# A change to a kernel

A Trainium2 kernel in raw Bass. Each change is traced through the code before it is run; then its result is given, and at the end why.

## The inputs

From the reference program:

~~~python
kernel_name = 'mk_gnn_resnorm_d2_gnn_r64_e0b596'
~~~

The reference program's inputs, by name, type and shape:

~~~text
x: float32 [100000, 32]
src: int32 [25000]
dst: int32 [25000]
edge_attr_16: float32 [25000, 16]
L0_gnn_drone_feat: float32 [64, 16]
L0_gnn_node_W: float32 [64, 32]
L0_gnn_node_b: float32 [64]
L0_gnn_drone_W: float32 [64, 16]
L0_gnn_drone_b: float32 [64]
L0_gnn_convW0: float32 [256, 64]
L0_gnn_att_src0: float32 [4, 64]
L0_gnn_att_dst0: float32 [4, 64]
L0_gnn_convb0: float32 [64]
L0_gnn_ln_g0: float32 [64]
L0_gnn_ln_b0: float32 [64]
L0_gnn_convW1: float32 [256, 64]
L0_gnn_att_src1: float32 [4, 64]
L0_gnn_att_dst1: float32 [4, 64]
L0_gnn_convb1: float32 [64]
L0_gnn_ln_g1: float32 [64]
L0_gnn_ln_b1: float32 [64]
L0_gnn_out_W: float32 [32, 64]
L0_gnn_out_b: float32 [32]
L1_gnn_W_bond: float32 [16, 1024]
L1_gnn_b_bond: float32 [1024]
L1_gnn_W_ih: float32 [96, 32]
L1_gnn_W_hh: float32 [96, 32]
L1_gnn_b_ih: float32 [96]
L1_gnn_b_hh: float32 [96]
~~~

## The kernel

This version passes the check below. Parts that the changes do not touch are left out, as marked.

~~~python
import numpy as np
import concourse.bass as bass
from concourse import mybir
from contextlib import ExitStack
F32 = mybir.dt.float32
I32 = mybir.dt.int32
ALU = mybir.AluOpType
ACT = mybir.ActivationFunctionType
AX = mybir.AxisListType
P = 128
N_NODES, N_EDGES = 100000, 25000
XF, HF, HEADS, BONDF, STEPS = 32, 64, 4, 16, 4
# ... lines 13 to 57 left out
def build(nc, x, src, dst, attr, consts, weights, prep, bondw, sel, out):
    ctx = ExitStack()
    with ctx:
# ... lines 61 to 89 left out
        ps = ctx.enter_context(nc.psum_tensor("ps", [P, 8, 512], F32))
# ... lines 91 to 112 left out
        def barrier(eng, who, clear=()):
            ends[who] += 1
            eng.drain().then_inc(phase_ended, 1)
            if who == "sp":
# ... lines 117 to 119 left out
                eng.sem_inc(phase_begins, 1)
# ... lines 121 to 141 left out
        flags_ready = sem("flags_ready")
        dense_done = sem("dense_done")
        rows_ready = sem("rows_ready")
        put_h1, put_x1, got_x1 = (sem(n) for n in ("put_h1", "put_x1", "got_x1"))
        out_done = sem("out_done")
        agg_stored, put_out = sem("agg_stored"), sem("put_out")
        prep_pe, prep_dve = sem("prep_pe"), sem("prep_dve")
        sentinel_ready = sem("sentinel_ready")
        fl, fl_pe = sem("fl"), sem("fl_pe")
        tl_d, tl_p = sem("tl_d"), sem("tl_p")
        sx, sx_act = sem("sx"), sem("sx_act")
        sc = sem("sc")
        pw = r1[:, 0:V_END]
        dsel = l12[0:16, 0:1536]
        fill = alpha[:, 0:128]
        pos_fill = alpha[:, 128:128 + NP // P].bitcast(I32)
        def prep_sp(sp):
            sp.dma_start(kc[:], consts).then_inc(ld, 16)
            sp.dma_start(wt[:], weights).then_inc(ld, 16)
            sp.dma_start(pw, prep).then_inc(ld, 16)
            sp.dma_start(dsel, sel).then_inc(ld, 16)
            sp.dma_start(src_t, src.rearrange("(p t) -> p t", t=T)).then_inc(ld_keys, 16)
            sp.dma_start(dst_t, dst.rearrange("(p t) -> p t", t=T)).then_inc(ld_keys, 16)
            sp.dma_start(pay_s[:, :, 2:PAY], attr.rearrange("(p t) c -> p t c", t=T)).then_inc(ld_pay, 16)
            sp.wait_ge(sentinel_ready, 3)
            for r in (0, EP + 1):
                sp.dma_start(sort_d[r:r + 1, :], fill[0:1, 0:2].bitcast(I32)).then_inc(init_dram, 16)
                sp.dma_start(sort_s[r:r + 1, :], fill[0:1, 0:PAY]).then_inc(init_dram, 16)
            sp.dma_start(pos_tab[0:NP, :].rearrange("(p n) c -> p (n c)", p=P), pos_fill).then_inc(init_dram, 16)
            sp.dma_start(agg_tab[EP:EP + P, :], fill[:, 64:64 + XF]).then_inc(init_dram, 16)
            sp.wait_ge(init_dram, 16 * 6)
        def prep_dve_(dve):
            v = nc.vector
            v.memset(fill[:, 0:64].bitcast(I32), SENTINEL).then_inc(sentinel_ready, 1)
            v.memset(fill[:, 64:128], 0.0).then_inc(sentinel_ready, 1)
            v.memset(pos_fill, EP).then_inc(sentinel_ready, 1)
            v.memset(dcol(D_EPS), EPS)
            dve.wait_ge(ld, 64)
            dve.wait_ge(prep_pe, 1)
            v.tensor_tensor(dcol(D_C0), ps[:, 0, 0:1], col(C_NODEB), ALU.add).then_inc(prep_dve, 1)
            dve.wait_ge(prep_dve, 1)
            v.tensor_tensor(dcol(D_C0), dcol(D_C0), col(C_DRONEB), ALU.add)
            for l in range(2):
                v.tensor_single_scalar(dv[:, D_WC[l]:D_WC[l] + P], ps[:, 1 + l, 0:P], 1.0 / HEADS, ALU.mult)
                v.tensor_copy(dv[:, D_RS[l]:D_RS[l] + 24], ps[:, 1 + l, 128:152])
                v.tensor_copy(dv[:, D_RD[l]:D_RD[l] + 24], ps[:, 1 + l, 152:176])
                v.tensor_copy(dcol(D_BC[l]), ps[:, 1 + l, 176:177])
            v.tensor_copy(dv[:, D_OA:D_OA + 2 * P], ps[:, 3, 0:2 * P])
            v.tensor_copy(dcol(D_OBC), ps[:, 3, 256:257])
            v.tensor_tensor(dcol(D_BR), col(C_BIHR), col(C_BHHR), ALU.add)
            v.tensor_tensor(dcol(D_BZ), col(C_BIHZ), col(C_BHHZ), ALU.add).then_inc(prep_dve, 1)
            dve.wait_ge(prep_dve, 2)
            v.tensor_single_scalar(dcol(D_NBZ), dcol(D_BZ), -1.0, ALU.mult)
        def prep_pe_(pe):
            mm = nc.tensor.matmul
            pe.wait_ge(ld, 64)
            mm(ps[:, 0, 0:1], pw[:, V_DW:V_DW + P], pw[:, V_DF:V_DF + 1], start=True, stop=True)
            for l in range(2):
                wh = [pw[:, V_WH[l] + h * P:V_WH[l] + (h + 1) * P] for h in range(HEADS)]
                for h in range(HEADS):
                    mm(ps[:, 1 + l, 0:P], wh[h], k(K_C64), start=h == 0, stop=h == HEADS - 1)
                for h in range(HEADS):
                    mm(ps[:, 1 + l, 128:152], wh[h], pw[:, V_AS[l] + 24 * h:V_AS[l] + 24 * h + 24],
                       start=h == 0, stop=h == HEADS - 1)
                for h in range(HEADS):
                    mm(ps[:, 1 + l, 152:176], wh[h], pw[:, V_AD1[l] + 24 * h:V_AD1[l] + 24 * h + 24],
                       start=h == 0, stop=False)
                    mm(ps[:, 1 + l, 152:176], wh[h], pw[:, V_AD2[l] + 24 * h:V_AD2[l] + 24 * h + 24],
                       start=False, stop=h == HEADS - 1)
                mm(ps[:, 1 + l, 176:177], k(K_C64), col(C_CONVB[l]), start=True, stop=True)
            mm(ps[:, 3, 0:P], pw[:, V_OA:V_OA + P], k(K_C32), start=True, stop=True)
            mm(ps[:, 3, P:2 * P], pw[:, V_OB:V_OB + P], k(K_C32), start=True, stop=True)
            mm(ps[:, 3, 256:257], k(K_C32), col(C_OUTB), start=True, stop=True).then_inc(prep_pe, 1)
        src_t, dst_t = r3[:, 0:T].bitcast(I32), r3[:, T:2 * T].bitcast(I32)
        pay_d = r3[:, 2 * T:4 * T].bitcast(I32).rearrange("p (t c) -> p t c", c=2)
        pay_s = nst[:].rearrange("p (t c) -> p t c", c=PAY)
        pay_si = nst[:].bitcast(I32).rearrange("p (t c) -> p t c", c=PAY)
        digit_i, digit, rank = (r3[:, (4 + i) * T:(5 + i) * T] for i in range(3))
        digit_i = digit_i.bitcast(I32)
        hist, start, junk, ones_b = (r3[:, 8 * T + 512 * i:8 * T + 512 * (i + 1)] for i in range(4))
# ... lines 222 to 227 stand in the diff
            ins.then_inc(s_dv, 1)
            n_dv[0] += 1
            dve.wait_ge(s_dv, n_dv[0])
        def sort_start(dve):
            v = nc.vector
            v.memset(ones_b[:], 1.0)
            dve.wait_ge(ld_keys, 32)
            v.tensor_copy(pay_d[:, :, 0], src_t)
            v.tensor_copy(pay_d[:, :, 1], dst_t)
            v.tensor_copy(pay_si[:, :, 0], src_t)
            v.tensor_copy(pay_si[:, :, 1], dst_t)
        def sort_digits(dve, i):
            v, bins = nc.vector, BINS[i]
            key = (dst_t, src_t, pay_d[:, :, 1], pay_si[:, :, 0])[i]
            if i == 2:
                dve.wait_ge(ld_tmp_d, 16)
            if i == 3:
                dve.wait_ge(ld_tmp_s, 16)
            if i < 2:
                chain_dv(dve, v.tensor_single_scalar(digit_i, key, 255, ALU.bitwise_and))
            else:
                chain_dv(dve, v.tensor_single_scalar(digit_i, key, 8, ALU.logical_shift_right))
            v.tensor_copy(digit, digit_i)
            chain_dv(dve, v.memset(hist[:, 0:bins], 0.0))
        def sort_count(dve, i, base, pair, slot):
            v, bins = nc.vector, BINS[i]
            for u in range(CE // SLOTS):
                e = pair * CE + (slot * (CE // SLOTS) + u - 6 * i * CE)
                v.scalar_tensor_tensor(out=hist[:, 0:bins], in0=k(K_IOTA, bins), scalar=digit[:, bass.ds(e, 1)],
                                       in1=hist[:, 0:bins], op0=ALU.is_equal, op1=ALU.add).then_inc(s_dv, 1)
                dve.wait_ge(s_dv, e + (base + 1))
        def sort_starts(dve, i):
            v, bins = nc.vector, BINS[i]
            v.tensor_copy(start[:, 0:bins], hist[:, 0:bins]).then_inc(s_hist, 1)
            dve.wait_ge(s_pref, i + 1)
            chain_dv(dve, v.tensor_tensor_scan(junk[:, 0:bins], ones_b[:, 0:bins], ps[:, 5, 0:bins], 0.0,
                                               ALU.mult, ALU.add))
            chain_dv(dve, v.tensor_tensor(junk[:, 0:bins], junk[:, 0:bins], ps[:, 5, 0:bins], ALU.subtract))
            chain_dv(dve, v.tensor_tensor(start[:, 0:bins], junk[:, 0:bins], ps[:, 4, 0:bins], ALU.add))
            dve.sem_inc(s_pref_used, 1)
        def sort_rank(dve, i, base, pair, slot):
            v, bins = nc.vector, BINS[i]
            for u in range(*((0, 4) if slot % 2 == 0 else (4, 7))):
                e = pair * RE + (slot // 2 * 7 + u - (6 * i + COUNT_PAIRS) * RE)
                d = digit[:, bass.ds(e, 1)]
                v.scalar_tensor_tensor(out=junk[:, 0:bins], in0=k(K_IOTA, bins), scalar=d,
                                       in1=start[:, 0:bins], op0=ALU.is_equal, op1=ALU.mult,
                                       accum_out=rank[:, bass.ds(e, 1)]).then_inc(s_dv, 1)
                dve.wait_ge(s_dv, e * 2 + (base + 1))
                v.scalar_tensor_tensor(out=start[:, 0:bins], in0=k(K_IOTA, bins), scalar=d,
                                       in1=start[:, 0:bins], op0=ALU.is_equal,
                                       op1=ALU.add).then_inc(s_dv, 1)
                dve.wait_ge(s_dv, e * 2 + (base + 2))
        def sort_dve(dve):
            sort_start(dve)
            for i in range(4):
                b0, b1, b2 = 12 * i, 12 * i + 2 * COUNT_PAIRS, 12 * i + 12
                sort_digits(dve, i)
                base = n_dv[0]
                dense_dve(dve, b0, b1, lambda pair, slot: sort_count(dve, i, base, pair, slot))
                n_dv[0] += T
                sort_starts(dve, i)
                base = n_dv[0]
                dense_dve(dve, b1, b2, lambda pair, slot: sort_rank(dve, i, base, pair, slot))
                n_dv[0] += 2 * T
                nc.vector.tensor_single_scalar(rank_i[i], rank, float(i // 2), ALU.add)\
                    .then_inc(rank_ready, 1)
            dense_dve(dve, 48, DB)
        def sort_pe(pe):
            mm = nc.tensor.matmul
# ... lines 298 to 303 stand in the diff
                dense_pe(pe, 12 * i + 2 * COUNT_PAIRS, 12 * i + 12)
            dense_pe(pe, 48, DB)
        dense_sems = phase_sems("dn", "x0 x1 tr xt hm h z zc sq v sd rs rt re r tn rl hn t1 t1e free xtr xe st")
        dn = dense_sems[0:2]
        (dn_tr, dn_xt, dn_hm, dn_h, dn_z, dn_zc, dn_sq, dn_v, dn_sd, dn_rs, dn_rt, dn_re, dn_r, dn_tn, dn_rl,
         dn_hn, dn_t1, dn_t1e, dn_free, dn_xtr, dn_xe, dn_st) = dense_sems[2:]
        phase_over(dense_sems)
        off = [0]
        def lay(region, n):
            off[0] += n
            return region[:, off[0] - n:off[0]]
        xr, xt_b = [lay(r2, 512) for _ in range(2)], [lay(r2, 512) for _ in range(2)]
        hb, h1b, zc, sq, tn = ([lay(r2, 1024) for _ in range(2)] for _ in range(5))
        h1o = [stage[:, s * 1024:(s + 1) * 1024] for s in range(2)]
        x1o = [stage[:, 2048 + s * 512:2560 + s * 512] for s in range(2)]
        rst = [stage[:, 3072 + s * 16:3088 + s * 16] for s in range(2)]
        rtt = [stage[0:16, 3104 + s * P:3104 + (s + 1) * P] for s in range(2)]
        x_blk = x.rearrange("(b p n) f -> b p (n f)", p=P, n=16)
        h1_blk = h1_tab[0:NP, :].rearrange("(b p n) f -> b p (n f)", p=P, n=16)
        x1_blk = x1_tab[0:NP, :].rearrange("(b p n) f -> b p (n f)", p=P, n=16)
        out_blk = out[0:NP, :].rearrange("(b p n) f -> b p (n f)", p=P, n=16)
        def blk(ap, b):
            return ap[bass.ds(b, 1)].rearrange("o p f -> (o p) f")
        def pairs(eng, first, n, body):
            if n - first > 1:
                with eng.Fori(first // 2, n // 2) as i:
                    body(2 * i, i, 2)
            if n % 2:
                body(n - 1, n // 2, 1)
        def two(s, lo):
            return ps[:, 4 * s + 2 * lo:4 * s + 2 * lo + 2, :]
        def wide(ap):
            return ap.rearrange("p (k c) -> p k c", k=2)
        def dense_sp(sp, first, n):
            def load(b, s):
                sp.dma_start(xr[s], blk(x_blk, b)).then_inc(dn[s], 16)
            def store(b, s):
                sp.wait_ge(dn_t1e, b + s + 3)
                sp.dma_start(blk(h1_blk, b + s), h1o[s]).then_inc(dn_st, 16)
                sp.wait_ge(dn_xe, b + s + 3)
                sp.dma_start(blk(x1_blk, b + s), x1o[s]).then_inc(dn_st, 16)
                sp.wait_ge(dn_st, 32 * b + 32 * s + 32)
                sp.sem_inc(dn_free, 1)
            if first == 0:
                sp.sem_inc(dn_free, 2)
            load(first, 0)
            load(first + 1, 1)
            with sp.Fori(first // 2, n // 2 - 1) as i:
                sp.wait_ge(dn_tr, 2 * i + 2)
                load(2 * i + 2, 0)
                load(2 * i + 3, 1)
                store(2 * i, 0)
                store(2 * i, 1)
            if n % 2:
                sp.wait_ge(dn_tr, n - 1)
                load(n - 1, 0)
            b = n // 2 * 2 - 2
            store(b, 0)
            store(b, 1)
            if n % 2:
                store(n - 1, 0)
        def dense_pe(pe, first, n):
            mm, tr = nc.tensor.matmul, nc.tensor.transpose
            def body(b, i, ns):
                def stats(kk, units):
                    for s in range(ns):
                        pe.wait_ge(dn_sq, 6 * i + ns * kk + s + 1)
                        for j in range(units):
                            c, w = (j % 4 * P + j // 4 * 512, 2) if units == 8 else (j * P, 4)
                            at_ = 4 * (j % 4) + 2 * (j // 4) if units == 8 else 4 * j
                            m = mm(ps[:, 4 * s + 2, at_:at_ + w], sq[s][:, c:c + P],
                                   k(K_J2 if w == 2 else K_J4, w), start=True, stop=True)
                        m.then_inc(dn_v, 1)
                    for s in range(ns):
                        pe.wait_ge(dn_rs, 6 * i + ns * kk + s + 1)
                        tr(ps[0:16, 4 * s + 2, P:2 * P], rst[s], ident).then_inc(dn_rt, 1)
                    for s in range(ns):
                        pe.wait_ge(dn_re, 6 * i + ns * kk + s + 1)
                        for j in range(units):
                            if units == 8:
                                w0 = (4 * (j % 4) + 2 * (j // 4)) * 64
                                o = ps[:, 4 * s + 2 + j // 4, j % 4 * P:(j % 4 + 1) * P]
                            else:
                                w0 = 1024 + j * P
                                o = ps[:, 4 * s + 3, j * P:(j + 1) * P]
                            m = mm(o, dsel[:, w0:w0 + P], rtt[s], start=True, stop=True)
                        m.then_inc(dn_r, 1)
                for s in range(ns):
                    pe.wait_ge(dn[s], 16 * i + 16)
                    pe.wait_ge(dn_xe, b + s + 1)
                    for j in range(4):
                        t = tr(ps[:, 4 * s, j * P:(j + 1) * P], xr[s][:, j * P:(j + 1) * P], ident)
                    t.then_inc(dn_tr, 1)
                for s in range(ns):
                    pe.wait_ge(dn_xt, b + s + 1)
                    for h in range(2):
                        m = mm(ps[:, 4 * s + 2 + h, :], wt[:, (W_H0A, W_H0B)[h]:(W_H0A, W_H0B)[h] + P],
                               xt_b[s], start=True, stop=True)
                    m.then_inc(dn_hm, 1)
                for l in range(2):
                    for s in range(ns):
                        if l == 0:
                            pe.wait_ge(dn_h, b + s + 1)
                        else:
                            pe.wait_ge(dn_hn, 4 * i + s + 1)
                        for h in range(2):
                            m = mm(ps[:, 4 * s + h, :], dv[:, D_WC[l]:D_WC[l] + P],
                                   (hb, h1b)[l][s][:, h * 512:(h + 1) * 512], start=True, stop=True)
                        m.then_inc(dn_z, 1)
                    if l == 1:
                        for s in range(ns):
                            for j in range(8):
                                t = tr(ps[:, 4 * s + 2 + j // 4, j % 4 * P:(j % 4 + 1) * P],
                                       h1b[s][:, j * P:(j + 1) * P], ident)
                            t.then_inc(dn_t1, 1)
                        for s in range(ns):
                            pe.wait_ge(dn_t1e, b + s + 3)
                    stats(l, 8)
                for s in range(ns):
                    pe.wait_ge(dn_hn, 4 * i + ns + s + 1)
                    mm(ps[:, 4 * s, :], k(K_C32), xt_b[s], start=True, stop=False)
                    mm(ps[:, 4 * s, :], dv[:, D_OA:D_OA + P], hb[s][:, 0:512], start=False, stop=False)
                    mm(ps[:, 4 * s, :], dv[:, D_OB:D_OB + P], hb[s][:, 512:1024], start=False,
                       stop=True).then_inc(dn_z, 1)
                stats(2, 4)
                for s in range(ns):
                    pe.wait_ge(dn_tn, 6 * i + 2 * ns + s + 1)
                    for j in range(4):
                        t = tr(ps[:, 4 * s + 1, j * P:(j + 1) * P], tn[s][:, j * P:(j + 1) * P], ident)
                    t.then_inc(dn_xtr, 1)
            pairs(pe, first, n, body)
        def dense_act(act, first, n):
            a = nc.scalar.activation
            def body(b, i, ns):
                def stats(kk):
                    for s in range(ns):
                        act.wait_ge(dn_v, 6 * i + ns * kk + s + 1)
                        a(rst[s], ps[:, 4 * s + 2, 0:16], ACT.Sqrt, bias=dcol(D_EPS)).then_inc(dn_sd, 1)
                    for s in range(ns):
                        act.wait_ge(dn_rt, 6 * i + ns * kk + s + 1)
                        a(rtt[s], ps[0:16, 4 * s + 2, P:2 * P], ACT.Identity).then_inc(dn_re, 1)
                for s in range(ns):
                    act.wait_ge(dn_tr, b + s + 1)
                    a(xt_b[s], ps[:, 4 * s, :], ACT.Identity).then_inc(dn_xt, 1)
                for s in range(ns):
                    act.wait_ge(dn_hm, b + s + 1)
                    a(wide(hb[s]), two(s, 1), ACT.Identity, bias=dcol(D_C0)).then_inc(dn_h, 1)
                for l in range(2):
# ... lines 452 to 457 stand in the diff
                        act.wait_ge(dn_tn, 6 * i + ns * l + s + 1)
                        a(tn[s], tn[s], ACT.Relu, bias=col(C_B[l]), scale=col(C_G[l])).then_inc(dn_rl, 1)
                for s in range(ns):
                    act.wait_ge(dn_z, 6 * i + ns * 2 + s + 1)
# ... lines 462 to 467 stand in the diff
            def body(b, i, ns):
                slot = [0]
                def meanwhile(slots):
                    for _ in range(slots if between and ns == 2 else 0):
                        between(i, slot[0])
                        slot[0] += 1
                def norm(kk, slots):
                    meanwhile(slots[0])
                    for s in range(ns):
                        dve.wait_ge(dn_sd, 6 * i + ns * kk + s + 1)
                        v.reciprocal(rst[s], rst[s]).then_inc(dn_rs, 1)
                    meanwhile(slots[1])
                    for s in range(ns):
                        dve.wait_ge(dn_r, 6 * i + ns * kk + s + 1)
                        dve.wait_ge(dn_zc, 6 * i + ns * kk + s + 1)
                        if kk < 2:
                            v.tensor_tensor(wide(tn[s]), wide(zc[s]), two(s, 1), ALU.mult).then_inc(dn_tn, 1)
                        else:
                            v.tensor_tensor(tn[s][:, 0:512], zc[s][:, 0:512], ps[:, 4 * s + 3, :],
# ... lines 487 to 509 stand in the diff
        border = [r2[:, 7512 + P * i:7640 + P * i] for i in range(3)]
        nfl = [0]
        def flags_dve(dve, order):
            v = nc.vector
            def chain(ins):
                ins.then_inc(fl, 1)
                nfl[0] += 1
                dve.wait_ge(fl, nfl[0])
            dve.wait_ge((ld_kid_d, ld_kid_s)[order], 48)
            if order == 1:
                chain(v.tensor_copy(kid_s, pay_si[:, :, 0:2]))
            key = (kid_d[:, :, 1], kid_s[:, :, 0])[order]
            edge = (edge_d, edge_s)[order]
            nsf, pmx = ((ns_f, pm), (ns_fs, pm_s))[order]
            put = (put_d, put_s)[order]
            v.tensor_copy(kx[:, 0:1], edge[:, 1 - order:2 - order])
            v.tensor_copy(kx[:, T + 1:T + 2], edge[:, 3 - order:4 - order])
            chain(v.tensor_copy(kx[:, 1:T + 1], key))
            chain(v.tensor_tensor(nsf, kx[:, 1:T + 1], kx[:, 0:T], ALU.is_equal))
            chain(v.tensor_tensor_scan(pmx, nsf, nsf, 1.0, ALU.mult, ALU.min))
            chain(v.memset(nsf[:, 0:1], 0.0))
            chain(v.tensor_tensor(kt, kx[:, 1:T + 1], kx[:, 2:T + 2], ALU.is_equal))
            if order == 0:
                chain(v.tensor_tensor_scan(sm[:, ::-1], kt[:, ::-1], kt[:, ::-1], 1.0, ALU.mult, ALU.min))
                chain(v.tensor_copy(nl_f, kt))
                chain(v.memset(nl_f[:, T - 1:T], 0.0))
            chain(v.tensor_scalar(kt, kt, -1.0, 1.0, ALU.mult, ALU.add))
            if order == 0:
                chain(v.tensor_copy(last, kt))
                for a, b in ((ns_neg, ns_f), (nl_neg, nl_f), (pm_neg, pm), (sm_neg, sm)):
                    chain(v.tensor_scalar(a, b, 1.0, BIG, ALU.subtract, ALU.mult))
            chain(v.tensor_tensor(kx[:, 1:T + 1], kx[:, 1:T + 1], k(K_JUNK, T), ALU.subtract))
            chain(v.tensor_tensor(kx[:, 1:T + 1], kx[:, 1:T + 1], kt, ALU.mult))
            chain(v.tensor_tensor(put, kx[:, 1:T + 1], k(K_JUNK, T), ALU.add))
            if order == 0:
                chain(v.tensor_single_scalar(border[0], ident, pm[:, T - 1:T], ALU.mult))
                chain(v.tensor_single_scalar(border[1], ident, sm[:, 0:1], ALU.mult))
            else:
                chain(v.tensor_copy(pos_val, k(K_EDGE, T)))
                chain(v.tensor_single_scalar(border[2], ident, pm_s[:, T - 1:T], ALU.mult))
            v.memset(lanes[:], 1.0).then_inc(flags_ready, 1)
            dve.wait_ge(fl_pe, order + 1)
            for i, row in ((0, row_f), (1, row_r)) if order == 0 else ((2, row_fs),):
                chain(v.tensor_copy(row[0:64, :], ps[0:64, 7, i * P:(i + 1) * P]))
            if order == 0:
                chain(v.tensor_scalar(row_fn[0:64, :], row_f[0:64, :], 1.0, BIG, ALU.subtract, ALU.mult))
                chain(v.tensor_scalar(row_rn[0:64, :], row_r[0:64, :], 1.0, BIG, ALU.subtract, ALU.mult))
        def flags_pe(pe, order):
            pe.wait_ge(flags_ready, order + 1)
            for i in ((0, 1), (2,))[order]:
                m = nc.tensor.matmul(ps[0:64, 7, i * P:(i + 1) * P], lanes[:, 0:64], border[i],
                                     start=True, stop=True)
            m.then_inc(fl_pe, 1)
        ntl = {"d": 0, "p": 0, "pe_d": 0, "pe_p": 0}
        def carry_dve(dve, ends, kk, row, op0, op1, first, reverse=False):
            v = nc.vector
            def chain(ins):
                ins.then_inc(tl_d, 1)
                ntl["d"] += 1
            chain(v.tensor_copy(end_c[:, 0:kk], ends))
            ntl["p"] += 1
            dve.wait_ge(tl_p, ntl["p"])
            if reverse:
                v.memset(lanes[0:kk, P:P + 1], first)
                chain(v.tensor_tensor_scan(lanes[0:kk, 0:P][:, ::-1], row[0:kk, :][:, ::-1],
                                           ps[0:kk, 6, 0:P][:, ::-1], first, op0, op1))
            else:
                v.memset(lanes[0:kk, 0:1], first)
                chain(v.tensor_tensor_scan(lanes[0:kk, 1:P + 1], row[0:kk, :], ps[0:kk, 6, 0:P], first,
                                           op0, op1))
            ntl["p"] += 1
            dve.wait_ge(tl_p, ntl["p"])
            chain(v.tensor_copy(carry[:, 0:kk], ps[:, 7, 0:kk]))
            dve.wait_ge(tl_d, ntl["d"])
        def carry_pe(pe, kk, reverse=False):
            tr = nc.tensor.transpose
            ntl["pe_d"] += 1
            pe.wait_ge(tl_d, ntl["pe_d"])
            tr(ps[0:kk, 6, 0:P], end_c[:, 0:kk], ident).then_inc(tl_p, 1)
            ntl["pe_d"] += 1
# ... lines 590 to 605 left out
        def gat_logits(l):
# ... lines 607 to 611 left out
            def sp_(sp):
# ... lines 613 to 623 left out
                def body(b, half, slot, ahead=True):
                    if ahead:
                        sp.wait_ge(s_l12, b + 1)
                        sp.sem_inc(s_off, 1)
# ... lines 628 to 634 left out
                    sp.sem_inc(s_free, 1)
                sp.wait_ge((x_in, h1_in)[l], 1)
                sp.sem_inc(s_free, 2)
# ... lines 638 to 675 left out
            def act_(act):
                a = nc.scalar.activation
                def body(b, half, slot):
                    act.wait_ge(s_free, b + 1)
                    for q in range(QB):
                        act.wait_ge(s_tr, QB * b + q + 1)
                        if l == 0:
                            a(xtb[slot][:, q * 256:(q + 1) * 256], ps[:, q % 2, 0:256],
                              ACT.Identity).then_inc(s_xt, 1)
                            act.wait_ge(s_hm, QB * b + q + 1)
                            a(ht[slot][:, q].rearrange("p h d c -> p (h d c)"), ps[:, 2 + q % 2, :],
                              ACT.Identity, bias=dcol(D_C0)).then_inc(s_ht, 1)
                        else:
                            a(ht[slot][:, q, :, 0, :], ps[:, q % 2, 0:256].rearrange("p (h c) -> p h c", h=2),
                              ACT.Identity).then_inc(s_ht, 1)
                    act.wait_ge(s_lg, QB * b + QB)
                    a(l12v[:, :, bass.ds(b * BT, BT)],
                      ps[:, 4 + slot, 0:12 * BT].rearrange("p (t j) -> p j t", j=12),
                      ACT.Identity).then_inc(s_l12, 1)
                act.sem_inc((s_xt, s_ht)[l], 2)
                act.sem_inc(s_l12, 1)
# ... lines 697 to 700 left out
        def softmax_dve(dve, l):
# ... lines 702 to 706 left out
            def scan(o, flag, val, first, op0, op1, rev=False):
                if rev:
                    return v.tensor_tensor_scan(o[:, ::-1], flag[:, ::-1], val[:, ::-1], first, op0, op1)
                return v.tensor_tensor_scan(o, flag, val, first, op0, op1)
# ... lines 711 to 742 left out
            dve.sem_inc(sx_act, 1)
# ... lines 744 to 781 left out
        def gat_values(l):
# ... lines 783 to 808 left out
            def dve_(dve):
# ... lines 810 to 831 left out
                dve.sem_inc(s_pr, 2)
# ... lines 833 to 853 left out
        def gat_post(l):
# ... lines 855 to 866 left out
            def sp_(sp):
# ... lines 868 to 877 left out
                def body(b, half, slot, ahead=True):
# ... lines 879 to 881 left out
                    if l == 0:
# ... lines 883 to 885 left out
                        sp.sem_inc(s_free, 1)
                if l == 0:
                    sp.sem_inc(s_free, 2)
# ... lines 889 to 956 left out
            def act_(act):
                a = nc.scalar.activation
                def body(b, half, slot):
                    for i, couple in couples:
                        w = NU * b + i
                        def stats(kk):
# ... lines 963 to 966 left out
                            for g, q0, nq in couple:
                                act.wait_ge(s_rt, per * w + 2 * kk + g + 1)
                                a(prt[g][0:4 * nq, :], ps[0:4 * nq, 4 + g, P:2 * P],
                                  ACT.Identity).then_inc(s_re, 1)
                        for g, q0, nq in couple:
                            act.wait_ge(s_tr, w + g + 1)
                            a(pst[g][:, 0:nq * 256], ps[:, g, 0:nq * 256], ACT.Identity).then_inc(s_st, 1)
                        for g, q0, nq in couple:
# ... lines 975 to 977 left out
                            a(pzc[g][:, 0:nq * 256], ps[:, 2 + g, 0:nq * 256], ACT.Identity,
# ... lines 979 to 984 left out
                        if l == 1:
                            for g, q0, nq in couple:
# ... lines 987 to 990 left out
                                a(pzc[g][:, 0:m], ps[:, 6 + g, 0:m], ACT.Identity,
# ... lines 992 to 994 left out
            def dve_(dve):
# ... lines 996 to 1005 left out
                def body(b, half, slot):
# ... lines 1007 to 1010 left out
                    for i, couple in couples:
                        w = NU * b + i
                        def norm(kk):
                            for g, q0, nq in couple:
                                dve.wait_ge(s_sd, per * w + 2 * kk + g + 1)
                                v.reciprocal(prs[g][:, 0:4 * nq], prs[g][:, 0:4 * nq]).then_inc(s_rs, 1)
                            for g, q0, nq in couple:
                                n = nq * (256, P)[kk]
                                dve.wait_ge(s_r, per * w + 2 * kk + g + 1)
                                dve.wait_ge(s_zc, per * w + 2 * kk + g + 1)
                                v.tensor_tensor(ptn[g][:, 0:n], pzc[g][:, 0:n], ps[:, 4 + g, 0:n],
                                                ALU.mult).then_inc(s_tn, 1)
                        norm(0)
# ... lines 1024 to 1028 left out
                        if l == 1:
                            norm(1)
# ... lines 1031 to 1039 left out
                    dve.sem_inc(rows_ready, 1)
                dve.sem_inc(s_oe, 2)
# ... lines 1042 to 1055 left out
        def dgru_sp(sp):
            def load(b, slot):
                sp.dma_start(gxr[slot], blk(x1_blk, b)).then_inc(gi[slot], 16)
            def body(b, i, ns):
                for s in range(ns):
# ... lines 1061 to 1063 left out
                    sp.sem_inc(q_free, 1)
            sp.dma_start(qsel, sel[:, 1024:1536]).then_inc(q_sel, 16)
            sp.wait_ge(put_x1, ALL)
            sp.sem_inc(q_free, 2)
# ... lines 1068 to 1078 left out
            sp.sem_inc(out_done, 1)
# ... lines 1080 to 1123 left out
        def dgru_act(act):
            a = nc.scalar.activation
            def body(b, i, ns):
                for s in range(ns):
                    act.wait_ge(q_tr, b + s + 1)
                    a(gx[s], ps[:, 6 + s, :], ACT.Identity).then_inc(q_x, 1)
# ... lines 1130 to 1142 left out
                for s in range(ns):
                    act.wait_ge(q_c, b + s + 1)
                    a(g_z[s], ps[:, 3 * s, :], ACT.Square).then_inc(q_sq, 1)
                    a(g_r[s], ps[:, 3 * s, :], ACT.Identity).then_inc(q_zc, 1)
# ... lines 1147 to 1149 left out
                for s in range(ns):
                    act.wait_ge(q_rt, b + s + 1)
                    a(qrt[s], ps[0:16, 3 * s + 1, P:2 * P], ACT.Identity).then_inc(q_re, 1)
            pairs(act, 0, DB, body)
        def dgru_dve(dve):
# ... lines 1155 to 1189 left out
            dve.sem_inc(q_oe, 2)
# ... lines 1191 to 1225 left out
        def init_act(act):
            a = nc.scalar.activation
            def body(b, half, slot):
                act.wait_ge(mi_tr, b + 1)
                for o, d in ((hs, 0), (hd, 1)):
                    for p, (c, n) in enumerate(PARTS):
                        last_ = a(o[:, bass.ds(b * SB + c, n)], ps[:, 2 * d + p, 0:n], ACT.Identity)
                last_.then_inc(mi_cp, 2)
            act.sem_inc(mi_cp, 1)
# ... lines 1235 to 1287 left out
        def msg_dve(dve, m):
# ... lines 1289 to 1291 left out
            dve.sem_inc(mg_pr, 2)
            dve.sem_inc(mg_y, 1)
# ... lines 1294 to 1310 left out
        def rows_dve(dve, m):
# ... lines 1312 to 1314 left out
            if m == 0:
                dve.sem_inc(r_free, 2)
            loop(dve, EB, body)
            dve.wait_ge(r_free, EB * (m + 1) + 2)
        def rows_sp(sp, m):
            def body(b, half, slot):
# ... lines 1321 to 1324 left out
                sp.sem_inc(r_free, 1)
            loop(sp, EB, body)
            sp.sem_inc(agg_stored, 1)
# ... lines 1328 to 1351 left out
        def srcgru_act(act, m):
            s = es
            a = nc.scalar.activation
            def body(b, half, slot):
                for p, (c, n) in enumerate(PARTS):
                    w = 2 * EB * m + 2 * b + p
                    act.wait_ge(s["tr"], w + 1)
                    a(e_at[p], ps[:, 4 * p + 3, 0:n], ACT.Identity).then_inc(s["at"], 1)
# ... lines 1360 to 1387 left out
        def srcgru_dve(dve, m):
# ... lines 1389 to 1396 left out
            if m == 0:
                dve.sem_inc(es["h"], 2)
# ... lines 1399 to 1401 left out
        def dst_sp(sp, m):
# ... lines 1403 to 1406 left out
            def body(b, slot, ahead=True):
# ... lines 1408 to 1410 left out
                sp.sem_inc(s["free"], 1)
# ... lines 1412 to 1467 left out
        def dst_act(act, m):
            s = ed
            a = nc.scalar.activation
            def body(b, half, slot):
                for p, (c, n) in enumerate(PARTS):
                    w = 2 * EB * m + 2 * b + p
                    act.wait_ge(s["tr"], w + 1)
                    a(e_at[p], ps[:, 0, 0:n], ACT.Identity).then_inc(s["at"], 1)
# ... lines 1476 to 1482 left out
        def dst_dve(dve, m):
            s = ed
            def gru(b, half, slot):
                def parts(p):
                    c, n = PARTS[p]
                    w = 2 * EB * m + 2 * b + p
                    def first():
# ... lines 1490 to 1494 left out
                    return [first, second]
                return [None, None] + parts(0) + [None] + parts(1)
            if m == 0:
                dve.sem_inc(s["u"], 1)
                dve.sem_inc(s["h"], 2)
                dve.sem_inc(s["free"], 2)
# ... lines 1501 to 1545 left out
        def final_act(act):
            a = nc.scalar.activation
            def body(b, half, slot):
                for p, (c, n) in enumerate(PARTS):
                    act.wait_ge(fs["c"], 2 * b + p + 1)
                    a(e_z[p], ps[:, 4 * p, 0:n], ACT.Square).then_inc(fs["sq"], 1)
                    a(e_r[p], ps[:, 4 * p, 0:n], ACT.Identity).then_inc(fs["zc"], 1)
# ... lines 1553 to 1555 left out
                for p, (c, n) in enumerate(PARTS):
                    act.wait_ge(fs["rt"], 2 * b + p + 1)
                    a(f_rt[p], ps[0:n // XF, 4 * p + 1, P:2 * P], ACT.Identity).then_inc(fs["re"], 1)
            loop(act, EB, body)
        def final_dve(dve):
            v = nc.vector
            def body(b, half, slot):
# ... lines 1563 to 1579 left out
                dve.sem_inc(rows_ready, 1)
# ... lines 1581 to 1587 left out
        def _(sp):
# ... lines 1589 to 1591 left out
            sp.sem_inc(dense_done, 1)
# ... lines 1593 to 1710 left out
        def _(pool):
# ... lines 1712 to 1726 left out
            def gather_blocks(parts, arrived):
                for t in range(T + 1):
                    if t == T or (t > BT and t % BT == 4):
                        b = (t - 1) // BT if t == T else t // BT - 1
                        pool.wait_ge((got_even, got_odd)[b % 2], counts[b % 2])
                        pool.sem_inc(arrived, 1)
# ... lines 1733 to 1856 left out
~~~

## The check

Each version is built for the chip and then run in the instruction-level simulator with its race detector on. The run must end, and the outputs must be finite and agree with the reference within bounds. A version can fail by a data race, a semaphore race, a deadlock, NaN or inf, wrong values, a read of memory that it has not written, or a refusal by the build. The simulator fills memory that was never written with NaN and refuses most reads of bytes that still belong to an earlier tile.

## Change 1, to the kernel above

~~~diff
--- before.py
+++ after.py
@@ -222,6 +222,7 @@
         s_hist, s_pref, s_pref_used, s_dv = sem("s_hist"), sem("s_pref"), sem("s_pref_used"), sem("s_dv")
         BINS = [BINS_LO, BINS_LO, BINS_HI, BINS_HI]
         COUNT_PAIRS, RANK_PAIRS, SLOTS = 2, 4, 14
+        SPREAD = ((4, 1, 1), (2, 1, 1), (2, 1, 1))
         CE, RE = T // COUNT_PAIRS, T // RANK_PAIRS
         n_dv = [0]
         def chain_dv(dve, ins):
@@ -298,6 +299,7 @@
             for i, bins in enumerate(BINS):
                 dense_pe(pe, 12 * i, 12 * i + 2 * COUNT_PAIRS)
                 pe.wait_ge(s_hist, i + 1)
+                pe.wait_ge(dn_xe, 12 * i + 2 * COUNT_PAIRS + 2)
                 mm(ps[:, 4, 0:bins], k(K_LT), start[:, 0:bins], start=True, stop=True)
                 mm(ps[:, 5, 0:bins], ones_b[:, 0:P], start[:, 0:bins], start=True, stop=True).then_inc(s_pref, 1)
                 pe.wait_ge(s_pref_used, i + 1)
@@ -452,6 +454,12 @@
                     for s in range(ns):
                         act.wait_ge(dn_z, 6 * i + ns * l + s + 1)
                         a(wide(sq[s]), two(s, 0), ACT.Square, bias=dcol(D_BC[l])).then_inc(dn_sq, 1)
+                    for s in range(ns if l == 1 else 0):
+                        act.wait_ge(dn_free, b + s + 1)
+                        act.wait_ge(dn_t1, b + s + 1)
+                        a(h1o[s].rearrange("p (j h c) -> p h j c", j=4, h=2),
+                          two(s, 1).rearrange("p h (j c) -> p h j c", j=4), ACT.Identity).then_inc(dn_t1e, 1)
+                    for s in range(ns):
                         a(wide(zc[s]), two(s, 0), ACT.Identity, bias=dcol(D_BC[l])).then_inc(dn_zc, 1)
                     stats(l)
                     for s in range(ns):
@@ -462,6 +470,11 @@
                     a(sq[s][:, 0:512], ps[:, 4 * s, :], ACT.Square, bias=dcol(D_OBC)).then_inc(dn_sq, 1)
                     a(zc[s][:, 0:512], ps[:, 4 * s, :], ACT.Identity, bias=dcol(D_OBC)).then_inc(dn_zc, 1)
                 stats(2)
+                for s in range(ns):
+                    act.wait_ge(dn_xtr, b + s + 1)
+                    a(x1o[s], ps[:, 4 * s + 1, :], ACT.Identity).then_inc(dn_xe, 1)
+            act.sem_inc(dn_t1e, 2)
+            act.sem_inc(dn_xe, 2)
             pairs(act, first, n, body)
         def dense_dve(dve, first, n, between=None):
             v = nc.vector
@@ -487,23 +500,11 @@
                                             ALU.mult).then_inc(dn_tn, 1)
                     meanwhile(slots[2])
                 for l in range(2):
-                    norm(l, ((4, 2, 1), (1, 2, 1))[l])
+                    norm(l, SPREAD[l])
                     for s in range(ns):
                         dve.wait_ge(dn_rl, 4 * i + ns * l + s + 1)
                         v.tensor_tensor((h1b, hb)[l][s], (hb, h1b)[l][s], tn[s], ALU.add).then_inc(dn_hn, 1)
-                    if l == 0:
-                        for s in range(ns):
-                            dve.wait_ge(dn_free, b + s + 1)
-                            dve.wait_ge(dn_t1, b + s + 1)
-                            v.tensor_copy(h1o[s].rearrange("p (j h c) -> p h j c", j=4, h=2),
-                                          two(s, 1).rearrange("p h (j c) -> p h j c", j=4)).then_inc(dn_t1e, 1)
-                norm(2, (1, 1, 1))
-                for s in range(ns):
-                    dve.wait_ge(dn_xtr, b + s + 1)
-                    v.tensor_copy(x1o[s], ps[:, 4 * s + 1, :]).then_inc(dn_xe, 1)
-            if first == 0:
-                dve.sem_inc(dn_t1e, 2)
-                dve.sem_inc(dn_xe, 2)
+                norm(2, SPREAD[2])
             pairs(dve, first, n, body)
         kx = r2[:, 7000:7000 + T + 2]
         kt = r2[:, 7256:7256 + T]
~~~

### Trace

1. The diff by hunk.
 - Hunk 1 adds `SPREAD = ((4, 1, 1), (2, 1, 1), (2, 1, 1))`.
 - Hunk 2 adds `pe.wait_ge(dn_xe, 12 * i + 2 * COUNT_PAIRS + 2)` before the sort matmuls into banks 4 and 5.
 - Hunk 3 splits ACT's sq/zc loop. At l == 1 it puts the h1 evacuation between them (banks 4s+2 and 4s+3 to `h1o`, waits `dn_free` and `dn_t1`, increments `dn_t1e`).
 - Hunk 4 adds the x1 evacuation on ACT (bank 4s+1 to `x1o`, wait `dn_xtr`, increment `dn_xe`) and two unguarded `act.sem_inc(..., 2)`.
 - Hunk 5 makes `norm(l, SPREAD[l])` set the slot split.
 - Hunk 6 removes both evacuations, their waits and the guarded initial increments from DVE.

2. Slot counts. `SLOTS` is 14. The old spread is 7 + 4 + 3 = 14. The new one is 6 + 4 + 4 = 14. `between(i, slot[0])` still runs slots 0 to 13 in order. `sort_count` gets every `e` and `sort_rank` every group of 4 or 3, so the expected `s_dv` values stay right. `SPREAD` is bound before any body is called.

3. Does the new PE wait block for ever? For i = 0, `dense_pe(pe, 0, 4)` covers blocks 0 to 3. The wait is for 0 + 4 + 2 = 6, and ACT supplies 2 + 4 = 6. For i = 1 the PE blocks end at 16 and the wait is 18. For i = 3 they end at 40 and the wait is 42. ACT's x1 step needs only `dn_xtr`, which PE has already issued. DVE, which sits at `s_pref`, is not needed for it, since its last `dn_tn` precedes `s_hist`. No cycle arises.

4. Is that wait enough for banks 4 and 5? With s = 1, bank 5 (4s+1) is last read by ACT's `a(x1o[s], ps[:, 4 * s + 1, :]...)`. Bank 4 is last read by ACT's kk = 2 `zc`, earlier on the same strict FIFO. The value 12i+6 cannot be reached before block 12i+3's copy completes, because PE has issued no later block. DVE's reads of banks 4 and 5 follow `s_pref`, while ACT stands at `dn_tr` for the next pair until PE passes `s_pref_used`. The deleted DVE wait is thus replaced.

5. Evacuation of h1, first pair (b=0, i=0, ns=2). PE waits `dn_hn` 1 and 2, writes z into banks 0,1 and 4,5, then transposes `h1b` into 2,3 and 6,7 and raises `dn_t1` to 1 and 2. ACT takes `dn_z` 3 and 4 for the two Squares, then `dn_free` 1 and 2 (the SP start gives 2), then `dn_t1` 1 and 2, and raises `dn_t1e` from 2 to 3 and 4. PE waits for `b + s + 3` = 3 and 4 before `stats(1)` writes bank 4s+2. No PE write meets the read.

6. Middle pair, b = 20, i = 10. `dn_free` must reach 21 and 22, so blocks up to 18 and 19 are stored. SP's `store(18, s)` needs `dn_t1e` 21/22 and `dn_xe` 21/22, both made by ACT in pair 9 before it reaches this point. Both `h1o[s]` and the later `x1o[s]` are therefore free, since x1 follows the same `dn_free` wait on ACT.

7. Last block, b = 48, i = 24, ns = 1, taking 49 blocks of 2048 rows for 100000 nodes. The `dn_z` wait at l = 1 is 144 + 1 + 1 = 146, and 48 blocks gave 144 plus two. `dn_free` must be 49, which is 2 + 47, so `store(46, 0)` has finished, and SP runs it before `store(48, 0)`. PE's `dn_t1e` wait of 51 equals 2 + 49. This closes arithmetically.

8. Is the late `zc` at l = 1 safe? It reads banks 4s and 4s+1 while PE writes 4s+2 and 4s+3. PE's next write to bank 4s waits `dn_hn` 4i+ns+s+1. DVE's add follows its `dve.wait_ge(dn_zc, ...)`. At l = 0 the next z matmuls also wait `dn_hn`. `zc[s]` itself is overwritten at l = 1 only after ACT's `dn_tn` wait of l = 0. In the next pair it comes after ACT's new `dn_xtr` wait, which PE raises only after `dn_tn` for kk = 2.

9. Waits that left DVE: `dn_free`, `dn_t1`, `dn_xtr`. Could DVE now overwrite `tn[s]` while PE transposes the last one? The next `tn` write waits `dn_r`, and the `dn_sd` wait before it comes from ACT after its own `dn_xtr` wait. `h1b` is rewritten in the next pair behind the same chain. The write of `hb` at l = 1 follows PE's l = 0 read through `dn_hn`, `dn_z`, `dn_sq`, `dn_v` and `dn_sd`. The l = 1 `tn` write after DVE's own read of it has the same chain. All stay ordered.

10. Next pair's PE writes. `pe.wait_ge(dn_xe, b + s + 1)` at b = 2 asks for 3 and 4, so ACT's x1 reads of banks 1 and 5 are complete before z goes there. Banks 4s+2 and 4s+3 are rewritten after `dn_xt`, and DVE's last read of 4s+3 was before `dn_tn`, on which PE waited.

11. Operands. ScalarE may read and write fp32 in these memories. The h1 copy has the same three free dims (2, 4, 128) on both sides and 1024 elements, under the 4K PSUM limit that the Trainium skill's ScalarE page gives. Existing ACT reads already span two banks through `two(s, 0)`. The Trainium skill's account of the operand encoding as a 4-D tensor layout leaves room for the three free dims.

12. Initial increments. The old code guarded them with `first == 0`, since `sort_dve` calls `dense_dve` in pieces. The new ones are unguarded. Would a second `dense_act` call add 2 again and let PE and SP run early? The call is in left-out lines. No printed ACT function interleaves sort work, and the ACT queue takes no part in sorting, so nothing printed shows a repeated call. With one call, the increment precedes `pairs`, PE's first `dn_xe` waits of 1 and 2 are met, and every `+3` wait needs both the 2 and real completions.

13. Weighing. The riskiest new access is ACT's read of bank 5 beside the sort matmul. It is closed by `pe.wait_ge(dn_xe, 12 * i + 2 * COUNT_PAIRS + 2)`. The residual doubt is the unprinted number of `dense_act` calls. If split, the surplus counts would cause a race, but no printed line supports that. The forecast is a pass.

Verdict before the run: it passes the check (chance of passing: 85 in 100).

### Result

The version passed the check.

## Why change 1 passed

A near version failed with a data race:

~~~text
PsumBankConflict: PSUM bank conflict (core 0): PE WRITE(ps) and the earlier Activation READ(ps) both use PSUM bank 5, partitions 0-31, and nothing orders them: the earlier instruction is Activation instruction #72 and engine PE is only synchronized with Activation instructions through #70.
Prior Instruction I-7436 : ACT Activation wait:S[dn_xtr]>=R[Activation_tmp_7355] out=[dt.float32@stage_set+2560:[[3584, 128], [1, 512]]] in=[dt.float32@ps_set+2560:[[4096, 128], [1, 512]], 0, 1, 0] func=ActivationFunctionType.Identity  update:S[dn_xe]++1
[cut]
~~~

From that version to this one:

~~~diff
--- before.py
+++ after.py
@@ -300,4 +300,5 @@
                 dense_pe(pe, 12 * i, 12 * i + 2 * COUNT_PAIRS)
                 pe.wait_ge(s_hist, i + 1)
+                pe.wait_ge(dn_xe, 12 * i + 2 * COUNT_PAIRS + 2)
                 mm(ps[:, 4, 0:bins], k(K_LT), start[:, 0:bins], start=True, stop=True)
                 mm(ps[:, 5, 0:bins], ones_b[:, 0:P], start[:, 0:bins], start=True, stop=True).then_inc(s_pref, 1)
~~~

The riskiest spot is the sort's use of PSUM bank 5. In the kernel before the change, DVE did `v.tensor_copy(x1o[s], ps[:, 4 * s + 1, :])` and later raised `s_hist`, so PE's `pe.wait_ge(s_hist, i + 1)` also covered that read. The change moves the read to ACT, which `s_hist` does not cover: DVE no longer waits for `dn_xtr` or for the copy.

The added `pe.wait_ge(dn_xe, 12 * i + 2 * COUNT_PAIRS + 2)` covers it. Blocks up to 12i+3 give 12i+4 increments and the start gives 2, so 12i+6 is reached only after block 12i+3's copy. That copy needs only PE transposes already issued, so no cycle arises.

The near version lacks exactly this line. Its message names an ACT read at `ps_set+2560` (2560 / 512 = bank 5) into `stage_set+2560`, which is `x1o[1]`, updating `dn_xe`, against a PE write with PE synchronized only through ACT #70. The PE instruction is cut; it is likely the `ps[:, 5, 0:bins]` matmul. Counting 36 activations per pair, #72 is likely the last one of the second pair, just before the first sort matmuls. The deciding rule, that two engines' accesses to one bank and quadrant must be ordered, is in the message and in the Trainium skill's PSUM page.

The trace in hindsight. The forecast was right. Step 4 decided it, with step 3 showing that the wait is reachable; step 13 named the same access that the near version's message reports. No step that bears on the verdict is false; step 1 only miscounts the hunks, since the printed diff has five and its "Hunk 5" and "Hunk 6" are both the last one. Recounted: slots 6 + 4 + 4 = 14, waits 6, 18 and 42, the last block's `dn_z` wait at l = 1 146, `dn_free` 49 = 2 + 47, `dn_t1e` 51 = 2 + 49. Step 12 rested on left-out lines, the number of `dense_act` calls; the pass shows that the unguarded `act.sem_inc(dn_xe, 2)` caused no detected fault, which fits a single call. The pass also settles, in the simulator, the operand shapes of step 11. Behaviour on a chip: not run.

To carry over. When a PSUM read moves to another engine, list the later writers of that bank and its later readers on other engines, the old engine included (here PE was ordered through `s_hist`), and check that each is now ordered, by its own wait or through another engine's, after the new engine's completion at the right count.
